# A change to a kernel

A Trainium2 kernel in raw Bass. Each change is traced through the code before it is run; then its result is given, and at the end why.

## The inputs

The reference program's inputs, by name, type and shape:

~~~text
r_item_his: int32 [512, 256]
r_seq_lens: int32 [512]
L0_rec_embedding: float32 [125000, 64]
L0_rec_gate_kernel: float32 [192, 256]
L0_rec_gate_bias: float32 [256]
L0_rec_cand_kernel: float32 [192, 128]
L0_rec_cand_bias: float32 [128]
~~~

## The kernel

This version passes the check below.

~~~python
import concourse.bass as bass
from concourse import mybir
from contextlib import ExitStack
F32 = mybir.dt.float32
F32R = mybir.dt.float32r
BF16 = mybir.dt.bfloat16
I32 = mybir.dt.int32
ALU = mybir.AluOpType
ACT = mybir.ActivationFunctionType
AX = mybir.AxisListType
P = 128
LANES = 2
HALF_STEPS = 2
QUAD_STEPS = 2 * HALF_STEPS
COLS = HALF_STEPS * LANES * P
HOLD = 2.0 ** 100
def gru_kernel(nc, item_his, seq_lens, embedding, gate_kernel, gate_bias, cand_kernel, cand_bias, out):
    B, T = item_his.shape
    N_ITEMS, D = embedding.shape
    H = cand_bias.shape[0]
    GROUPS = B // P
    assert GROUPS == 4 and H == P and 2 * D == P
    STEPS = 2 * T + 4 * QUAD_STEPS
    MASK_BLOCKS = -(-STEPS // P)
    REC = T + 2
    MAX_TURN = T // QUAD_STEPS + 1
    MAX_QUADS = MAX_TURN + T // QUAD_STEPS
    TURN_BITS = MAX_TURN.bit_length()
    QUAD_SHIFT = QUAD_STEPS.bit_length() - 1
    TURN_BLOCKS = -(-(MAX_QUADS + 2) // P)
    sorted_dram = nc.dram_tensor("sorted_dram", [B, REC], I32, kind="Internal").ap()
    ended_dram = nc.dram_tensor("ended_dram", [MASK_BLOCKS * P, LANES * P], BF16, kind="Internal").ap()
    turn_dram = nc.dram_tensor("turn_dram", [TURN_BLOCKS * P, LANES * P], I32, kind="Internal").ap()
    ctx = ExitStack()
    with ctx:
        def sb(name, shape, dt):
            return ctx.enter_context(nc.sbuf_tensor(name, shape, dt))
        def pb(name):
            return ctx.enter_context(nc.psum_tensor(name, [P, COLS], F32))
        def sem(name):
            return ctx.enter_context(nc.semaphore(name))
        len_row_i = sb("len_row_i", [P, B], I32)
        key_row = sb("key_row", [P, B], F32)
        number_row = sb("number_row", [P, B], F32)
        records = sb("records", [P, GROUPS, REC], I32)
        wrap = sb("wrap", [P, GROUPS, T], F32)
        number_col = sb("number_col", [P, GROUPS], F32)
        key_col = sb("key_col", [P, GROUPS], F32)
        above = sb("above", [P, B], F32)
        rank_f = sb("rank_f", [P, GROUPS], F32)
        rank_i = sb("rank_i", [P, GROUPS], I32)
        ranked = sb("ranked", [P, GROUPS, REC], I32)
        items = sb("items", [P, LANES, STEPS], I32)
        shifted = sb("shifted", [P, LANES, STEPS], I32)
        turn_col = sb("turn_col", [P, LANES], I32)
        turn_col_1 = sb("turn_col_1", [P, LANES], I32)
        turn_col_f = sb("turn_col_f", [P, LANES], F32)
        turn_bits = sb("turn_bits", [P, TURN_BITS, LANES], I32)
        before_turn = sb("before_turn", [P, LANES, T], I32)
        upper = sb("upper", [P, GROUPS], F32)
        mirror = sb("mirror", [P, GROUPS], F32)
        len_f = sb("len_f", [P, GROUPS], F32)
        diag = sb("diag", [P, GROUPS, P], F32)
        ones = sb("ones", [P, P], F32)
        zeros = sb("zeros", [P, P], F32)
        ident = sb("ident", [P, P], F32)
        len_row = sb("len_row", [P, GROUPS, P], F32)
        len_up = sb("len_up", [P, GROUPS, P], I32)
        quad_row = sb("quad_row", [P, GROUPS, P], I32)
        turn_row = sb("turn_row", [P, LANES, P], F32)
        turn_step = sb("turn_step", [P, LANES, P], F32)
        column_quads = sb("column_quads", [P, LANES, P], F32)
        most = sb("most", [P, 1], F32)
        counts = sb("counts", [P, 1], I32)
        second_end = sb("second_end", [P, LANES, P], F32)
        step_col = sb("step_col", [P, MASK_BLOCKS], F32)
        in_first = sb("in_first", [P, LANES, P], F32)
        in_second = sb("in_second", [P, LANES, P], F32)
        past_turn = sb("past_turn", [P, LANES, P], F32)
        ended = sb("ended", [P, MASK_BLOCKS, LANES * P], BF16)
        turns = sb("turns", [P, TURN_BLOCKS, LANES * P], I32)
        w_x = sb("w_x", [P, 3 * H], F32)
        w_x_hi = sb("w_x_hi", [P, 3 * H], F32R)
        w_x_lo = sb("w_x_lo", [P, 3 * H], F32R)
        w_h = sb("w_h", [P, 3 * H], F32)
        bias_row = sb("bias_row", [1, 3 * H], F32)
        bias_rest = sb("bias_rest", [1, 2, 3 * H], F32)
        bias_part = sb("bias_part", [1, 4, 3 * H], BF16)
        bias_w = sb("bias_w", [4, 3 * H], BF16)
        turn_now = sb("turn_now", [P, LANES, P], I32)
        item_now = [sb(f"item_now{j}", [P, 4], I32) for j in range(2)]
        x_raw = [sb(f"x_raw{j}", [P, 4, D], F32) for j in range(2)]
        x_split = [sb(f"x_split{j}", [P, 4, 2, D], F32) for j in range(2)]
        x_parts = [sb(f"x_parts{j}", [P, COLS], F32R) for j in range(2)]
        aux = [sb(f"aux{j}", [4, COLS], BF16) for j in range(2)]
        h = [sb(f"h{l}", [P, P], F32) for l in range(LANES)]
        r_gate = [sb(f"r_gate{l}", [P, P], F32) for l in range(LANES)]
        u_gate = [sb(f"u_gate{l}", [P, P], F32) for l in range(LANES)]
        rh = [sb(f"rh{l}", [P, P], F32) for l in range(LANES)]
        fresh = [sb(f"fresh{l}", [P, P], F32) for l in range(LANES)]
        kept = [sb(f"kept{l}", [P, P], F32) for l in range(LANES)]
        cand = [sb(f"cand{l}", [P, P], F32) for l in range(LANES)]
        first_final = [sb(f"first_final{l}", [P, P], F32) for l in range(LANES)]
        final_rows = sb("final_rows", [P, GROUPS, H], F32)
        RC = [[pb(f"RC{l}{j}") for j in range(2)] for l in range(LANES)]
        U = [pb(f"U{l}") for l in range(LANES)]
        xT = [pb(f"xT{j}") for j in range(2)]
        s_in_len = sem("in_len")
        s_in_his = sem("in_his")
        s_in_w = sem("in_w")
        s_in_bias = sem("in_bias")
        s_bias_rows = sem("bias_rows")
        s_const = sem("const")
        s_pool = sem("pool_chain")
        s_dve = sem("dve_chain")
        s_weights = sem("weights_ready")
        s_rank = sem("rank_ready")
        s_scattered = sem("scattered")
        s_ranked = sem("ranked_landed")
        s_diag = sem("diag_ready")
        s_lens = sem("lens_spread")
        s_counts = sem("counts_ready")
        s_items = sem("items_ready")
        s_ended = sem("ended_ready")
        s_ended_out = sem("ended_stored")
        s_aux = sem("aux_ready")
        s_item_now = sem("item_now_ready")
        s_item_seen = sem("item_now_seen")
        s_x = [sem(f"x_landed{j}") for j in range(2)]
        s_end = [sem(f"ended_landed{j}") for j in range(2)]
        s_xT = sem("xT_ready")
        s_hi = sem("hi_ready")
        s_lo = sem("lo_ready")
        s_parts = sem("x_parts_ready")
        s_xu = sem("x_update_done")
        s_h = [sem(f"h_ready{l}") for l in range(LANES)]
        s_rpre = [sem(f"r_pre{l}") for l in range(LANES)]
        s_upre = [sem(f"u_pre{l}") for l in range(LANES)]
        s_cpre = [sem(f"c_pre{l}") for l in range(LANES)]
        s_r = [sem(f"r_gate{l}") for l in range(LANES)]
        s_u = [sem(f"u_gate{l}") for l in range(LANES)]
        s_c = [sem(f"c_ready{l}") for l in range(LANES)]
        s_rh = [sem(f"rh_ready{l}") for l in range(LANES)]
        s_kept = [sem(f"kept_ready{l}") for l in range(LANES)]
        s_fresh = [sem(f"fresh_ready{l}") for l in range(LANES)]
        s_zeroed = sem("turned_zeroed")
        s_turns = sem("turns_ready")
        s_turns_out = sem("turns_stored")
        s_turn = sem("turn_landed")
        s_turn_seen = sem("turn_seen")
        s_final = sem("final_transposed")
        s_rows = sem("final_rows_ready")
        s_act = sem("act_table")
        s_out = sem("out_stored")
        s_loads_over = sem("loads_over")
        block = ctx.enter_context(nc.Block())
        def pair(lane):
            return slice(lane * HALF_STEPS * P, (lane + 1) * HALF_STEPS * P)
        def r_col(step):
            return slice(step * P, (step + 1) * P)
        def c_col(step):
            return r_col(HALF_STEPS + step)
        def quads(eng):
            eng.wait_ge(s_counts, 1)
            return eng.value_load(counts[0:1, 0:1], min_val=1, max_val=MAX_QUADS)
        @block.sync
        def _(sp):
            lens_1 = seq_lens.rearrange("(o b) -> o b", o=1)
            sp.dma_start(len_row_i[:, :], lens_1.to_broadcast([P, B])).then_inc(s_in_len, 16)
            sp.dma_start(records[:, :, T], seq_lens.rearrange("(p g) -> p g", g=GROUPS),
                         allow_slow_non_contiguous=True).then_inc(s_in_len, 16)
            sp.dma_start(records[:, :, 0:T], item_his.rearrange("(p g) t -> p g t", g=GROUPS)).then_inc(s_in_his, 16)
            for half in range(2):
                rows = slice(half * D, half * D + D)
                sp.dma_start(w_x[rows, 0:2 * H], gate_kernel[0:D, :]).then_inc(s_in_w, 16)
                sp.dma_start(w_x[rows, 2 * H:3 * H], cand_kernel[0:D, :]).then_inc(s_in_w, 16)
            sp.dma_start(w_h[:, 0:2 * H], gate_kernel[D:D + H, :]).then_inc(s_in_w, 16)
            sp.dma_start(w_h[:, 2 * H:3 * H], cand_kernel[D:D + H, :]).then_inc(s_in_w, 16)
            sp.dma_start(bias_row[:, 0:2 * H], gate_bias.rearrange("(o b) -> o b", o=1)).then_inc(s_in_bias, 16)
            sp.dma_start(bias_row[:, 2 * H:3 * H], cand_bias.rearrange("(o b) -> o b", o=1)).then_inc(s_in_bias, 16)
            sp.wait_ge(s_weights, 2)
            for row in range(4):
                sp.dma_start(bias_w[row:row + 1, :], bias_part[0:1, row, :]).then_inc(s_bias_rows, 16)
            sp.wait_ge(s_scattered, 16 * GROUPS)
            sp.dma_start(ranked[:, :, :], sorted_dram.rearrange("(g p) c -> p g c", p=P)).then_inc(s_ranked, 16)
            for blk in range(MASK_BLOCKS):
                sp.wait_ge(s_ended, blk + 1)
                sp.dma_start(ended_dram[blk * P:(blk + 1) * P, :], ended[:, blk, :]).then_inc(s_ended_out, 16)
            sp.wait_ge(s_ended_out, 16 * MASK_BLOCKS)
            for blk in range(TURN_BLOCKS):
                sp.wait_ge(s_turns, blk + 1)
                sp.dma_start(turn_dram[blk * P:(blk + 1) * P, :], turns[:, blk, :]).then_inc(s_turns_out, 16)
            sp.wait_ge(s_turns_out, 16 * TURN_BLOCKS)
            n = quads(sp)
            def load_turn(quad):
                row = turn_dram[bass.ds(quad, 1), :]
                sp.dma_start(turn_now[:, :, :].rearrange("p l b -> p (l b)"),
                             row.to_broadcast([P, LANES * P])).then_inc(s_turn, 16)
            def load_ended(j, first_step):
                rows = ended_dram[bass.ds(first_step, HALF_STEPS), :].rearrange("s (l b) -> l s b", l=LANES)
                sp.dma_start(aux[j][3:4, :].rearrange("o (l s b) -> o l s b", l=LANES, b=P),
                             rows.unsqueeze(0)).then_inc(s_end[j], 16)
            sp.wait_ge(s_aux, 1)
            load_ended(0, 0)
            load_ended(1, HALF_STEPS)
            load_turn(1)
            with sp.Fori(0, n) as q:
                for j in range(2):
                    sp.wait_ge(s_xu, 2 * q + j + 1)
                    load_ended(j, q * QUAD_STEPS + QUAD_STEPS + j * HALF_STEPS)
                sp.wait_ge(s_zeroed, q + 1)
                load_turn(q + 2)
            sp.wait_ge(s_end[0], 16 * n + 16)
            sp.wait_ge(s_end[1], 16 * n + 16)
            sp.wait_ge(s_turn, 16 * n + 16)
            sp.sem_inc(s_loads_over, 1)
        @block.gpsimd
        def _(pool):
            nc.gpsimd.iota(number_row[:, :], pattern=[[1, B]], base=0, channel_multiplier=0,
                           allow_small_or_imprecise_dtypes=True).then_inc(s_const, 1)
            nc.gpsimd.iota(number_col[:, :], pattern=[[1, GROUPS]], base=0, channel_multiplier=GROUPS,
                           allow_small_or_imprecise_dtypes=True).then_inc(s_const, 1)
            nc.gpsimd.iota(records[:, :, T + 1], pattern=[[1, GROUPS]], base=0,
                           channel_multiplier=GROUPS).then_inc(s_const, 1)
            nc.gpsimd.memset(ident[:, :], 0.0).then_inc(s_pool, 1)
            pool.wait_ge(s_pool, 1)
            nc.gpsimd.affine_select(out=ident[:, :], in_=ident[:, :], compare_op=ALU.not_equal, fill=1.0,
                                    base=0, pattern=[[-1, P]], channel_multiplier=1).then_inc(s_const, 1)
            nc.gpsimd.memset(zeros[:, :], 0.0)
            nc.gpsimd.memset(ones[:, :], 1.0).then_inc(s_const, 1)
            nc.gpsimd.iota(step_col[:, :], pattern=[[P, MASK_BLOCKS]], base=0, channel_multiplier=1,
                           allow_small_or_imprecise_dtypes=True).then_inc(s_const, 1)
            for j in range(2):
                last = nc.gpsimd.memset(aux[j][:, :], 1.0)
            last.then_inc(s_aux, 1)
            pool.wait_ge(s_rank, 1)
            for g in range(GROUPS):
                pool.indirect_dma_start(sorted_dram[:, :], bass.IndirectOffsetOnAxis(rank_i[:, g:g + 1], 0),
                                        records[:, g, :], None).then_inc(s_scattered, 16)
            pool.wait_ge(s_items, 1)
            n = quads(pool)
            def gather(j, k, first_step):
                now = nc.gpsimd.tensor_copy(item_now[j][:, :].rearrange("p (l s) -> p l s", l=LANES),
                                            items[:, :, bass.ds(first_step, HALF_STEPS)])
                now.then_inc(s_item_now, 1)
                pool.wait_ge(s_item_now, k + 1)
                pool.sem_inc(s_item_seen, 1)
                for c in range(4):
                    pool.indirect_dma_start(x_raw[j][:, c, :], None, embedding[:, :],
                                            bass.IndirectOffsetOnAxis(item_now[j][:, c:c + 1], 0)).then_inc(s_x[j], 16)
            gather(0, 0, 0)
            gather(1, 1, HALF_STEPS)
            pool.wait_ge(s_lo, 1)
            gather(0, 2, 2 * HALF_STEPS)
            with pool.Fori(0, n) as q:
                for j in range(2):
                    pool.wait_ge(s_lo, 2 * q + j + 2)
                    gather(1 - j, 2 * q + j + 3, q * QUAD_STEPS + (j + 3) * HALF_STEPS)
            for g in range(GROUPS):
                pool.wait_ge(s_rows, g + 1)
                pool.indirect_dma_start(out[:, :], bass.IndirectOffsetOnAxis(ranked[:, g, T + 1:T + 2], 0),
                                        final_rows[:, g, :], None).then_inc(s_out, 16)
            pool.wait_ge(s_out, 16 * GROUPS)
        @block.tensor
        def _(pe):
            pe.wait_ge(s_diag, GROUPS)
            for g in range(GROUPS):
                last = nc.tensor.matmul(xT[1][:, g * P:(g + 1) * P], ones[:, :], diag[:, g, :], start=True, stop=True)
            last.then_inc(s_lens, 1)
            pe.wait_ge(s_bias_rows, 64)
            pe.wait_ge(s_weights, 1)
            n = quads(pe)
            def transposes(j, k):
                pe.wait_ge(s_lo, k + 1)
                for c in range(4):
                    rows = x_split[j][:, c, :, :].rearrange("b t d -> b (t d)")
                    last = nc.tensor.transpose(xT[j][:, c * P:(c + 1) * P], rows, ident[:, :])
                last.then_inc(s_xT, 1)
            def x_side(out_cols, gate, lane, j, start):
                w = slice(gate * H, (gate + 1) * H)
                nc.tensor.matmul(out_cols, w_x_hi[:, w], x_parts[j][:, pair(lane)], start=start, stop=False,
                                 skip_group_check=True)
                nc.tensor.matmul(out_cols, w_x_lo[:, w], x_parts[j][:, pair(lane)], start=False, stop=False,
                                 skip_group_check=True)
                return nc.tensor.matmul(out_cols, bias_w[:, w], aux[j][:, pair(lane)], start=False, stop=False,
                                        skip_group_check=True)
            def x_reset(j, lane):
                return x_side(RC[lane][j][:, 0:HALF_STEPS * P], 0, lane, j, True)
            def x_candidate(j, lane):
                return x_side(RC[lane][j][:, HALF_STEPS * P:], 2, lane, j, False)
            def x_update(j, lane):
                return x_side(U[lane][:, 0:HALF_STEPS * P], 1, lane, j, True)
            def x_wait(j, k, ended_landed):
                pe.wait_ge(s_parts, LANES * k + LANES)
                pe.wait_ge(s_end[j], ended_landed)
            def recur(out_cols, gate, operand):
                w = slice(gate * H, (gate + 1) * H)
                return nc.tensor.matmul(out_cols, w_h[:, w], operand, start=False, stop=True, skip_group_check=True)
            def reset(j, step, lane, s):
                pe.wait_ge(s_h[lane], s + 1)
                recur(RC[lane][j][:, r_col(step)], 0, h[lane][:, :]).then_inc(s_rpre[lane], 1)
            def update(step, lane):
                recur(U[lane][:, r_col(step)], 1, h[lane][:, :]).then_inc(s_upre[lane], 1)
            def candidate(j, step, lane, s):
                pe.wait_ge(s_rh[lane], s + 1)
                recur(RC[lane][j][:, c_col(step)], 2, rh[lane][:, :]).then_inc(s_cpre[lane], 1)
            transposes(0, 0)
            transposes(1, 1)
            x_wait(0, 0, 16)
            for l in range(LANES):
                x_reset(0, l)
                x_candidate(0, l)
            with pe.Fori(0, n) as q:
                for j in range(2):
                    i = 1 - j
                    k = 2 * q + j
                    s = q * QUAD_STEPS + j * HALF_STEPS
                    reset(j, 0, 0, s)
                    x_update(j, 0)
                    update(0, 0)
                    transposes(j, k + 2)
                    candidate(j, 0, 0, s)
                    reset(j, 0, 1, s)
                    x_update(j, 1).then_inc(s_xu, 1)
                    update(0, 1)
                    x_wait(i, k + 1, (q + j + 1) * 16)
                    x_reset(i, 0)
                    candidate(j, 0, 1, s)
                    reset(j, 1, 0, s + 1)
                    update(1, 0)
                    x_candidate(i, 0)
                    x_reset(i, 1)
                    candidate(j, 1, 0, s + 1)
                    reset(j, 1, 1, s + 1)
                    update(1, 1)
                    x_candidate(i, 1)
                    candidate(j, 1, 1, s + 1)
            for l in range(LANES):
                pe.wait_ge(s_h[l], n * QUAD_STEPS + 1)
            pe.wait_ge(s_parts, LANES * (2 * n + 2))
            for g, state in enumerate((first_final[0], first_final[1], h[0], h[1])):
                nc.tensor.transpose(xT[1][:, g * P:(g + 1) * P], state[:, :], ident[:, :]).then_inc(s_final, 1)
        @block.scalar
        def _(act):
            def high_part(j, k, landed, transposed):
                act.wait_ge(s_x[j], landed)
                act.wait_ge(s_xT, transposed)
                nc.scalar.copy(x_split[j][:, :, 0, :].bitcast(F32R), x_raw[j][:, :, :]).then_inc(s_hi, 1)
            def operand(j, lane, k):
                act.wait_ge(s_xT, k + 1)
                nc.scalar.copy(x_parts[j][:, pair(lane)], xT[j][:, pair(lane)]).then_inc(s_parts, 1)
            def reset(j, step, lane, s):
                act.wait_ge(s_rpre[lane], s + 1)
                nc.scalar.activation(r_gate[lane][:, :], RC[lane][j][:, r_col(step)], ACT.Sigmoid).then_inc(s_r[lane], 1)
            def update(step, lane, s):
                act.wait_ge(s_upre[lane], s + 1)
                nc.scalar.activation(u_gate[lane][:, :], U[lane][:, r_col(step)], ACT.Sigmoid).then_inc(s_u[lane], 1)
            def candidate(j, step, lane, s):
                act.wait_ge(s_cpre[lane], s + 1)
                nc.scalar.activation(cand[lane][:, :], RC[lane][j][:, c_col(step)], ACT.Tanh).then_inc(s_c[lane], 1)
            act.wait_ge(s_const, 5)
            nc.scalar.activation(r_gate[0][:, 0:1], ones[:, 0:1], ACT.Sigmoid).then_inc(s_act, 1)
            n = quads(act)
            high_part(0, 0, 64, 0)
            high_part(1, 1, 64, 0)
            high_part(0, 2, 128, 1)
            for k in range(2):
                for lane in range(LANES):
                    operand(k, lane, k)
            with act.Fori(0, n) as q:
                for j in range(2):
                    s = q * QUAD_STEPS + j * HALF_STEPS
                    for step in range(HALF_STEPS):
                        for lane in range(LANES):
                            reset(j, step, lane, s + step)
                            update(step, lane, s + step)
                            if step == 0 and lane == 0:
                                high_part(1 - j, 2 * q + j + 3, (q + j + 2) * 64, 2 * q + j + 2)
                            candidate(j, step, lane, s + step)
                            if step == 1:
                                operand(j, lane, 2 * q + j + 2)
        @block.vector
        def _(dve):
            chain = [0]
            def link(ins):
                chain[0] += 1
                ins.then_inc(s_dve, 1)
                dve.wait_ge(s_dve, chain[0])
            dve.wait_ge(s_in_len, 32)
            dve.wait_ge(s_const, 3)
            top = float(T)
            for g_len, g_num, key in ((len_row_i[:, :], number_row[:, :], key_row[:, :]),
                                      (records[:, :, T], number_col[:, :], key_col[:, :])):
                link(nc.vector.tensor_scalar(key, g_len, top, 0.0, ALU.min, ALU.max))
                if g_len.shape[1] == GROUPS:
                    link(nc.vector.tensor_copy(records[:, :, T], key))
                link(nc.vector.scalar_tensor_tensor(key, key, float(B), g_num, ALU.mult, ALU.subtract))
            for g in range(GROUPS):
                link(nc.vector.tensor_scalar(above[:, :], key_row[:, :], key_col[:, g:g + 1], None, ALU.is_gt,
                                             ALU.add, accum_out=rank_f[:, g:g + 1]))
            link(nc.vector.tensor_scalar(upper[:, :], rank_f[:, :], float(B // 2), None, ALU.is_ge))
            link(nc.vector.tensor_scalar(mirror[:, :], rank_f[:, :], -2.0, float(B + B // 2 - 1), ALU.mult, ALU.add))
            link(nc.vector.tensor_tensor(mirror[:, :], mirror[:, :], upper[:, :], ALU.mult))
            link(nc.vector.tensor_tensor(rank_i[:, :], rank_f[:, :], mirror[:, :], ALU.add))
            dve.wait_ge(s_in_his, 16)
            his = records[:, :, 0:T]
            link(nc.vector.tensor_scalar(wrap[:, :, :], his, 0.0, float(N_ITEMS), ALU.is_lt, ALU.mult))
            link(nc.vector.tensor_tensor(wrap[:, :, :], wrap[:, :, :], his, ALU.add))
            link(nc.vector.tensor_scalar(his, wrap[:, :, :], 0.0, float(N_ITEMS - 1), ALU.max, ALU.min))
            nc.vector.memset(items[:, :, :].rearrange("p l s -> p (l s)"), 0).then_inc(s_rank, 1)
            dve.wait_ge(s_rank, 1)
            dve.wait_ge(s_in_w, 96)
            link(nc.vector.tensor_copy(w_x_hi[:, :], w_x[:, :]))
            nc.vector.tensor_tensor(w_x_lo[:, :], w_x[:, :], w_x_hi[:, :].bitcast(F32),
                                    ALU.subtract).then_inc(s_weights, 1)
            dve.wait_ge(s_in_bias, 32)
            link(nc.vector.memset(bias_part[0:1, 3, :], 0.0))
            link(nc.vector.memset(bias_part[0:1, 3, H:2 * H], HOLD))
            link(nc.vector.tensor_copy(bias_part[0:1, 0, :], bias_row[:, :]))
            link(nc.vector.tensor_tensor(bias_rest[:, 0, :], bias_row[:, :], bias_part[0:1, 0, :], ALU.subtract))
            link(nc.vector.tensor_copy(bias_part[0:1, 1, :], bias_rest[:, 0, :]))
            link(nc.vector.tensor_tensor(bias_rest[:, 1, :], bias_rest[:, 0, :], bias_part[0:1, 1, :], ALU.subtract))
            nc.vector.tensor_copy(bias_part[0:1, 2, :], bias_rest[:, 1, :]).then_inc(s_weights, 1)
            dve.wait_ge(s_ranked, 16)
            dve.wait_ge(s_const, 6)
            link(nc.vector.tensor_copy(len_f[:, :], ranked[:, :, T]))
            for g in range(GROUPS):
                nc.vector.tensor_scalar(diag[:, g, :], ident[:, :], len_f[:, g:g + 1], None,
                                        ALU.mult).then_inc(s_diag, 1)
            link(nc.vector.tensor_scalar(turn_col_1[:, :], ranked[:, 0:LANES, T], QUAD_SHIFT, None,
                                         ALU.logical_shift_right))
            link(nc.vector.tensor_scalar(turn_col[:, :], turn_col_1[:, :], 1.0, None, ALU.add))
            link(nc.vector.tensor_scalar(turn_col_f[:, :], turn_col[:, :], float(QUAD_STEPS), None, ALU.mult))
            for k in range(TURN_BITS):
                link(nc.vector.tensor_scalar(turn_bits[:, k, :], turn_col[:, :], k, 1,
                                             ALU.logical_shift_right, ALU.bitwise_and))
            dve.wait_ge(s_lens, 1)
            link(nc.vector.tensor_copy(len_row[:, :, :], xT[1][:, :].rearrange("p (g b) -> p g b", g=GROUPS)))
            first, second = slice(0, LANES), slice(LANES, 2 * LANES)
            link(nc.vector.tensor_scalar(len_up[:, first, :], len_row[:, first, :], float(QUAD_STEPS), None, ALU.add))
            link(nc.vector.tensor_scalar(len_up[:, second, :], len_row[:, second, :], float(QUAD_STEPS - 1), None, ALU.add))
            link(nc.vector.tensor_scalar(quad_row[:, :, :], len_up[:, :, :], QUAD_SHIFT, None, ALU.logical_shift_right))
            link(nc.vector.tensor_copy(turn_row[:, :, :], quad_row[:, first, :]))
            link(nc.vector.tensor_tensor(column_quads[:, :, :], turn_row[:, :, :], quad_row[:, second, :], ALU.add))
            link(nc.vector.reduce_max(most[:, :], column_quads[:, :, :], AX.XY))
            nc.vector.tensor_copy(counts[:, :], most[:, :]).then_inc(s_counts, 1)
            n = quads(dve)
            to = [shifted, items]
            if TURN_BITS % 2 == 0:
                to.reverse()
            link(nc.vector.memset(to[0][:, :, :].rearrange("p l s -> p (l s)"), 0))
            link(nc.vector.tensor_copy(to[0][:, :, 0:T], ranked[:, second, 0:T]))
            for k in range(TURN_BITS):
                src, dst = to[k % 2], to[1 - k % 2]
                shift = QUAD_STEPS << k
                reach = min(STEPS, T + 2 * shift)
                link(nc.vector.tensor_copy(dst[:, :, 0:STEPS], src[:, :, 0:STEPS]))
                link(nc.vector.copy_predicated(dst[:, :, shift:reach],
                                               turn_bits[:, k, :].unsqueeze(2).to_broadcast([P, LANES, reach - shift]),
                                               src[:, :, 0:reach - shift]))
            for l in range(LANES):
                link(nc.vector.tensor_scalar(before_turn[:, l, :], number_row[:, 0:T], turn_col_f[:, l:l + 1], None, ALU.is_lt))
            nc.vector.copy_predicated(items[:, :, 0:T], before_turn[:, :, :], ranked[:, first, 0:T]).then_inc(s_items, 1)
            link(nc.vector.tensor_scalar(turn_step[:, :, :], turn_row[:, :, :], float(QUAD_STEPS), None, ALU.mult))
            link(nc.vector.tensor_tensor(second_end[:, :, :], len_row[:, second, :], turn_step[:, :, :], ALU.add))
            for blk in range(MASK_BLOCKS):
                now = step_col[:, blk:blk + 1]
                link(nc.vector.tensor_scalar(in_first[:, :, :], len_row[:, first, :], now, None, ALU.is_gt))
                link(nc.vector.tensor_scalar(in_second[:, :, :], second_end[:, :, :], now, None, ALU.is_gt))
                link(nc.vector.tensor_scalar(past_turn[:, :, :], turn_step[:, :, :], now, None, ALU.is_le))
                link(nc.vector.tensor_tensor(in_second[:, :, :], in_second[:, :, :], past_turn[:, :, :], ALU.mult))
                link(nc.vector.tensor_tensor(in_first[:, :, :], in_first[:, :, :], in_second[:, :, :], ALU.add))
                nc.vector.tensor_scalar(ended[:, blk, :].rearrange("p (l b) -> p l b", l=LANES), in_first[:, :, :],
                                        0.5, None, ALU.is_lt).then_inc(s_ended, 1)
                dve.wait_ge(s_ended, blk + 1)
            for blk in range(TURN_BLOCKS):
                nc.vector.tensor_scalar(turns[:, blk, :].rearrange("p (l b) -> p l b", l=LANES), turn_row[:, :, :],
                                        step_col[:, blk:blk + 1], None, ALU.is_equal).then_inc(s_turns, 1)
            for l in range(LANES):
                link(nc.vector.memset(first_final[l][:, :], 0.0))
            nc.vector.memset(h[0][:, :], 0.0).then_inc(s_h[0], 1)
            link(nc.vector.memset(kept[1][:, :], 0.0))
            nc.vector.memset(fresh[1][:, :], 0.0).then_inc(s_fresh[1], 1)
            def low_part(j, k):
                dve.wait_ge(s_hi, k + 1)
                nc.vector.tensor_tensor(x_split[j][:, :, 1, :], x_raw[j][:, :, :], x_split[j][:, :, 0, :],
                                        ALU.subtract).then_inc(s_lo, 1)
            def reset(lane, s):
                dve.wait_ge(s_r[lane], s + 1)
                nc.vector.tensor_tensor(rh[lane][:, :], r_gate[lane][:, :], h[lane][:, :],
                                        ALU.mult).then_inc(s_rh[lane], 1)
            def keep(lane, s):
                dve.wait_ge(s_u[lane], s + 1)
                nc.vector.tensor_tensor(kept[lane][:, :], u_gate[lane][:, :], h[lane][:, :],
                                        ALU.mult).then_inc(s_kept[lane], 1)
            def turn(lane, s):
                dve.wait_ge(s_h[lane], s + 1)
                dve.wait_ge(s_kept[lane], s + 1)
                dve.sem_inc(s_turn_seen, 1)
                nc.vector.copy_predicated(first_final[lane][:, :], turn_now[:, lane, :], h[lane][:, :])
                return nc.vector.copy_predicated(kept[lane][:, :], turn_now[:, lane, :], zeros[:, :])
            def blend(lane, s):
                dve.wait_ge(s_c[lane], s + 1)
                nc.vector.scalar_tensor_tensor(fresh[lane][:, :], u_gate[lane][:, :], 1.0, cand[lane][:, :],
                                               ALU.subtract, ALU.mult).then_inc(s_fresh[lane], 1)
            def new_state(lane, count):
                dve.wait_ge(s_fresh[lane], count)
                nc.vector.tensor_tensor(h[lane][:, :], kept[lane][:, :], fresh[lane][:, :],
                                        ALU.subtract).then_inc(s_h[lane], 1)
            low_part(0, 0)
            low_part(1, 1)
            low_part(0, 2)
            with dve.Fori(0, n) as q:
                for j in range(2):
                    s0 = q * QUAD_STEPS + j * HALF_STEPS
                    for step in range(HALF_STEPS):
                        s = s0 + step
                        last = j == 1 and step == HALF_STEPS - 1
                        reset(0, s)
                        new_state(1, s + 1)
                        keep(0, s)
                        if last:
                            dve.wait_ge(s_turn, 16 * q + 16)
                            turn(0, s)
                        blend(0, s)
                        reset(1, s)
                        new_state(0, s + 1)
                        keep(1, s)
                        if last:
                            turn(1, s).then_inc(s_zeroed, 1)
                        if step == 0:
                            low_part(1 - j, 2 * q + j + 3)
                        blend(1, s)
            new_state(1, n * QUAD_STEPS + 1)
            dve.wait_ge(s_final, GROUPS)
            for g in range(GROUPS):
                nc.vector.tensor_copy(final_rows[:, g, :], xT[1][:, g * P:(g + 1) * P]).then_inc(s_rows, 1)
_INS = ["r_item_his", "r_seq_lens", "L0_rec_embedding", "L0_rec_gate_kernel", "L0_rec_gate_bias",
        "L0_rec_cand_kernel", "L0_rec_cand_bias"]
def kernel(**inputs):
    import numpy as _np
    import concourse.bacc as _bacc
    from concourse import mybir as _mybir
    from concourse.bass_utils import run_bass_kernel_spmd as _run
    nc = _bacc.Bacc("TRN2", target_bir_lowering=False, num_devices=1)
    arrays, args = {}, []
    for name in _INS:
        a = _np.ascontiguousarray(inputs[name])
        arrays[f"in_{name}_dram"] = a
        args.append(nc.dram_tensor(f"in_{name}_dram", a.shape, _mybir.dt.from_np(a.dtype), kind="ExternalInput").ap())
    shape = (inputs["r_item_his"].shape[0], inputs["L0_rec_cand_bias"].shape[0])
    args.append(nc.dram_tensor("out_0_dram", shape, _mybir.dt.float32, kind="ExternalOutput").ap())
    gru_kernel(nc, *args)
    r = _run(nc, [arrays], core_ids=[0])
    return r.results[0]["out_0_dram"]
~~~

## The check

Each version is built for the chip and then run in the instruction-level simulator with its race detector on. The run must end, and the outputs must be finite and agree with the reference within bounds. A version can fail by a data race, a semaphore race, a deadlock, NaN or inf, wrong values, a read of memory that it has not written, or a refusal by the build. The simulator fills memory that was never written with NaN and refuses most reads of bytes that still belong to an earlier tile. The race detector takes semaphore waits and drains, with what follows from them, as order. Queue order serves between TensorE's matmuls and transposes, except in the row-tile case below; on another engine it does not order a compute instruction's write after an earlier compute instruction's read, whatever the distance. It also counts as data races, when nothing orders them, two engines on one PSUM bank and 32-partition quadrant, reads included; two matmuls from different row tiles of one tiling mode into one bank and quadrant; and two Pool instructions in which different Q7 cores both read or both write the same 16 partitions, the cores being counted from each operand's start partition. A wait on an engine's compute instruction covers its earlier compute instructions. Most reads of SBUF or PSUM bytes last written under another tensor's name are refused, padding included.

## Change 1, to the kernel above

~~~diff
--- before.py
+++ after.py
@@ -270,12 +270,11 @@
             pe.wait_ge(s_bias_rows, 64)
             pe.wait_ge(s_weights, 1)
             n = quads(pe)
-            def transposes(j, k):
-                pe.wait_ge(s_lo, k + 1)
-                for c in range(4):
+            def transposes(j, lane):
+                for c in range(lane * HALF_STEPS, (lane + 1) * HALF_STEPS):
                     rows = x_split[j][:, c, :, :].rearrange("b t d -> b (t d)")
                     last = nc.tensor.transpose(xT[j][:, c * P:(c + 1) * P], rows, ident[:, :])
-                last.then_inc(s_xT, 1)
+                return last
             def x_side(out_cols, gate, lane, j, start):
                 w = slice(gate * H, (gate + 1) * H)
                 nc.tensor.matmul(out_cols, w_x_hi[:, w], x_parts[j][:, pair(lane)], start=start, stop=False,
@@ -304,36 +303,41 @@
             def candidate(j, step, lane, s):
                 pe.wait_ge(s_rh[lane], s + 1)
                 recur(RC[lane][j][:, c_col(step)], 2, rh[lane][:, :]).then_inc(s_cpre[lane], 1)
-            transposes(0, 0)
-            transposes(1, 1)
+            for k in range(2):
+                pe.wait_ge(s_lo, k + 1)
+                transposes(k, 0)
+                transposes(k, 1).then_inc(s_xT, 1)
             x_wait(0, 0, 16)
             for l in range(LANES):
                 x_reset(0, l)
                 x_candidate(0, l)
+            reset(0, 0, 0, 0)
             with pe.Fori(0, n) as q:
                 for j in range(2):
                     i = 1 - j
                     k = 2 * q + j
                     s = q * QUAD_STEPS + j * HALF_STEPS
-                    reset(j, 0, 0, s)
                     x_update(j, 0)
                     update(0, 0)
-                    transposes(j, k + 2)
                     candidate(j, 0, 0, s)
+                    x_wait(i, k + 1, (q + j + 1) * 16)
+                    x_reset(i, 0)
                     reset(j, 0, 1, s)
                     x_update(j, 1).then_inc(s_xu, 1)
                     update(0, 1)
-                    x_wait(i, k + 1, (q + j + 1) * 16)
-                    x_reset(i, 0)
+                    pe.wait_ge(s_lo, k + 3)
+                    transposes(j, 0)
+                    reset(j, 1, 0, s + 1)
                     candidate(j, 0, 1, s)
-                    reset(j, 1, 0, s + 1)
                     update(1, 0)
-                    x_candidate(i, 0)
+                    transposes(j, 1).then_inc(s_xT, 1)
                     x_reset(i, 1)
                     candidate(j, 1, 0, s + 1)
+                    x_candidate(i, 0)
                     reset(j, 1, 1, s + 1)
                     update(1, 1)
                     x_candidate(i, 1)
+                    reset(i, 0, 0, s + 2)
                     candidate(j, 1, 1, s + 1)
             for l in range(LANES):
                 pe.wait_ge(s_h[l], n * QUAD_STEPS + 1)
@@ -367,18 +371,27 @@
             for k in range(2):
                 for lane in range(LANES):
                     operand(k, lane, k)
+            reset(0, 0, 0, 0)
             with act.Fori(0, n) as q:
                 for j in range(2):
+                    i = 1 - j
+                    k = 2 * q + j
                     s = q * QUAD_STEPS + j * HALF_STEPS
-                    for step in range(HALF_STEPS):
-                        for lane in range(LANES):
-                            reset(j, step, lane, s + step)
-                            update(step, lane, s + step)
-                            if step == 0 and lane == 0:
-                                high_part(1 - j, 2 * q + j + 3, (q + j + 2) * 64, 2 * q + j + 2)
-                            candidate(j, step, lane, s + step)
-                            if step == 1:
-                                operand(j, lane, 2 * q + j + 2)
+                    update(0, 0, s)
+                    candidate(j, 0, 0, s)
+                    reset(j, 0, 1, s)
+                    update(0, 1, s)
+                    reset(j, 1, 0, s + 1)
+                    candidate(j, 0, 1, s)
+                    update(1, 0, s + 1)
+                    operand(j, 0, k + 2)
+                    candidate(j, 1, 0, s + 1)
+                    operand(j, 1, k + 2)
+                    reset(j, 1, 1, s + 1)
+                    update(1, 1, s + 1)
+                    high_part(i, k + 3, (q + j + 2) * 64, k + 2)
+                    reset(i, 0, 0, s + 2)
+                    candidate(j, 1, 1, s + 1)
         @block.vector
         def _(dve):
             chain = [0]
@@ -478,9 +491,8 @@
                                         step_col[:, blk:blk + 1], None, ALU.is_equal).then_inc(s_turns, 1)
             for l in range(LANES):
                 link(nc.vector.memset(first_final[l][:, :], 0.0))
-            nc.vector.memset(h[0][:, :], 0.0).then_inc(s_h[0], 1)
-            link(nc.vector.memset(kept[1][:, :], 0.0))
-            nc.vector.memset(fresh[1][:, :], 0.0).then_inc(s_fresh[1], 1)
+            for l in range(LANES):
+                nc.vector.memset(h[l][:, :], 0.0).then_inc(s_h[l], 1)
             def low_part(j, k):
                 dve.wait_ge(s_hi, k + 1)
                 nc.vector.tensor_tensor(x_split[j][:, :, 1, :], x_raw[j][:, :, :], x_split[j][:, :, 0, :],
@@ -503,35 +515,34 @@
                 dve.wait_ge(s_c[lane], s + 1)
                 nc.vector.scalar_tensor_tensor(fresh[lane][:, :], u_gate[lane][:, :], 1.0, cand[lane][:, :],
                                                ALU.subtract, ALU.mult).then_inc(s_fresh[lane], 1)
-            def new_state(lane, count):
-                dve.wait_ge(s_fresh[lane], count)
+            def new_state(lane, s):
+                dve.wait_ge(s_fresh[lane], s + 1)
                 nc.vector.tensor_tensor(h[lane][:, :], kept[lane][:, :], fresh[lane][:, :],
                                         ALU.subtract).then_inc(s_h[lane], 1)
             low_part(0, 0)
             low_part(1, 1)
             low_part(0, 2)
+            reset(0, 0)
             with dve.Fori(0, n) as q:
                 for j in range(2):
-                    s0 = q * QUAD_STEPS + j * HALF_STEPS
                     for step in range(HALF_STEPS):
-                        s = s0 + step
+                        s = q * QUAD_STEPS + j * HALF_STEPS + step
                         last = j == 1 and step == HALF_STEPS - 1
-                        reset(0, s)
-                        new_state(1, s + 1)
                         keep(0, s)
                         if last:
                             dve.wait_ge(s_turn, 16 * q + 16)
                             turn(0, s)
                         blend(0, s)
+                        new_state(0, s)
                         reset(1, s)
-                        new_state(0, s + 1)
                         keep(1, s)
                         if last:
                             turn(1, s).then_inc(s_zeroed, 1)
-                        if step == 0:
+                        if j != step:
                             low_part(1 - j, 2 * q + j + 3)
+                        reset(0, s + 1)
                         blend(1, s)
-            new_state(1, n * QUAD_STEPS + 1)
+                        new_state(1, s)
             dve.wait_ge(s_final, GROUPS)
             for g in range(GROUPS):
                 nc.vector.tensor_copy(final_rows[:, g, :], xT[1][:, g * P:(g + 1) * P]).then_inc(s_rows, 1)
~~~

### Trace

1. The hunks.
- PE `transposes`: split per lane (`xT[j]` columns 0:256 or 256:512); the `s_lo` wait and `s_xT` increment move to the caller.
- PE loop: `reset(0, 0, 0, 0)` moves before the loop and `reset(i, 0, 0, s + 2)` goes at the end. `x_wait`, `x_reset(i, 0)` and the transposes move. Touches `RC`, `U`, `xT`, `x_parts`, `aux`.
- ACT loop: unrolled by hand, with the same early reset; `operand` comes earlier, `high_part` later.
- DVE setup: both `h` are zeroed; the `kept[1]` and `fresh[1]` seeds go.
- DVE loop: `new_state` waits for `s + 1`; `reset(0, s + 1)` runs ahead; `low_part` runs when `j != step`; the tail `new_state` goes.

2. Prologue counts. PE makes `s_xT` 2. ACT makes `s_hi` 3 and `s_parts` 4. DVE makes `s_lo` 3 and `s_h` 1 per lane. Pool's loop gathers at q=0 wait for `s_lo >= 2` and `s_lo >= 3`, so gathers 3 and 4 need nothing from the loops. The early resets chain: PE waits `s_h[0] >= 1`, ACT `s_rpre[0] >= 1`, DVE `s_r[0] >= 1`, giving `s_rh[0]` = 1. `s_fresh[1]` starts at 0 and `blend(1, 0)` brings it to 1, which `new_state(1, 0)` wants. `kept[1]` and `fresh[1]` are written by `keep(1, 0)` and `blend(1, 0)` before that read.

3. Trip q=0, j=0 (k=0, s=0, i=1).
- PE `update(0, 0)` and `candidate(0,0,0,0)` run. `x_wait(1, 1, 16)` needs `s_parts >= 4`, met, and `s_end[1] >= 16`, from SP's prologue.
- `reset(0,0,1,0)` needs `s_h[1] >= 1`, met. `pe.wait_ge(s_lo, 3)` is met.
- `reset(0,1,0,1)` needs `s_h[0] >= 2`. DVE `keep(0,0)`, `blend(0,0)`, `new_state(0,0)` depend only on ACT's first update and candidate, which are fed.
- `candidate(0,0,1,0)` needs `s_rh[1] >= 1` from DVE `reset(1, 0)`, fed by ACT `reset(0,0,1,0)`.
- DVE step 0 has no `low_part` (j == step). `reset(0, 1)` waits on ACT `reset(0,1,0,1)`, fed. `blend(1,0)`, `new_state(1,0)` give `s_h[1]` = 2.
- PE raises `s_xT` to 3; ACT `operand(0, lane, 2)` waits for 3 and `s_parts` reaches 6.
- DVE step 1: `low_part(1, 3)` waits `s_hi >= 4`. ACT `high_part(1, 3, 128, 2)` follows `update(1,1,1)` and needs `s_x[1] >= 128` (gathers 1 and 3) and `s_xT >= 2`. `s_lo` becomes 4.
- PE `reset(1,0,0,2)` needs `s_h[0] >= 3`, from `new_state(0, 1)`, earlier in the same DVE step. The half completes.

4. Trip q=0, j=1 (k=1, s=2, i=0). Here `j != step` holds at step 0, so `low_part(0, 4)` comes in the first step and waits `dve.wait_ge(s_hi, k + 1)`, that is `s_hi >= 5`. Does ACT reach its fifth `high_part` without DVE passing that wait?
- PE runs `x_update(1,0)`, `update(0,0)`, `candidate(1,0,0,2)`. `x_wait(0, 2, 32)` needs `s_parts >= 6`, met, and `s_end[0] >= 32`, loaded after `s_xu >= 1`. `s_lo >= 4` is met.
- PE `reset(1,1,0,3)` needs `s_h[0] >= 4`, from `new_state(0, 2)`, which precedes the `low_part`. `candidate(1,0,1,2)` needs `s_rh[1] >= 3`, from `reset(1, 2)`, also earlier. `s_xT` becomes 4.
- PE then reaches `candidate(j, 1, 0, s + 1)`: `pe.wait_ge(s_rh[lane], s + 1)` with s = 3 means `s_rh[0] >= 4`.
- `s_rh[0]` stands at 3: prologue 1, `reset(0, 1)` 2, `reset(0, 2)` 3. The fourth increment is DVE `reset(0, s + 1)` at s = 2, the line directly after `low_part(1 - j, 2 * q + j + 3)`.
- ACT runs up to `operand(1, 0, 3)`, then `candidate(j, 1, 0, s + 1)` waits `s_cpre[0] >= 4`, which is the blocked PE matmul. `s_hi` is 4.
- The fifth increment of `s_hi` is `high_part(i, k + 3, (q + j + 2) * 64, k + 2)`, four calls further down ACT's stream, and nothing else increments it.

The cycle closes: DVE waits `s_hi >= 5`, ACT waits `s_cpre[0] >= 4`, PE waits `s_rh[0] >= 4`, and that increment sits behind DVE's wait. `n` has `min_val=1`, so every run enters this half.

5. Could a race come before that point? The Trainium skill, PSUM — Partial Sum Buffer, states that two engines on one bank and quadrant collide even at disjoint columns, so each check is per bank.
- `U[0]`: `x_update(1, 0)` follows `reset(1,0,0,2)` with `s_h[0] >= 3`, which follows `keep(0,1)` and its wait `s_u[0] >= 2` on ACT's last read. `update(1, 0)` follows `s_h[0] >= s + 2`, covering the step-0 read. `U[1]` has the same chain through `reset(j, ·, 1, ·)`.
- `RC[0][i]`: at j=1, `x_reset(0, 0)` follows `s_h[0] >= 3`, which covers ACT's candidate read at step 1 through `s_c[0] >= 2`. ACT next reads after `reset(i, 0, 0, s + 2)`, whose increment comes after `x_candidate(i, 0)`.
- `RC[1][i]`: `x_reset(0, 1)` follows `reset(1,0,1,2)` with `s_h[1] >= 3`, covering the old reads.
- Written bits: each `x_reset` (start) precedes its `x_candidate` on the same bank, in PE order.
- `xT[j]`: ACT reads only after the increment on the last transpose. The rewrite of `xT[0]` follows `s_parts >= 4`, and that of `xT[1]` follows `s_parts >= 6`.

6. SBUF reuse before the hang.
- `x_parts[j]`: ACT's `operand` waits on `s_xT`, raised after `x_update(j, 1)`, the last PE reader.
- `x_split[1]`: `high_part` waits `s_xT >= 2`, the transposes that read it.
- `r_gate[0]`: ACT's rewrite follows PE's `s_h[0]` wait, whose increment comes after DVE's `reset(0, s)`. `u_gate` and `cand` are covered by the same `s_h` chain.
- `rh[0]`: DVE's rewrite waits `s_r[0]`, which follows PE `reset`, issued after the `candidate` that read it.
- `h[lane]` in `new_state`: the wait on `s_fresh` covers DVE's earlier `keep` and `reset`. PE's `update` read is covered through `s_u`.
- `kept[0]` rewrite: `keep` waits `s_u[0]`, reached through PE's wait on the previous `new_state`.
- `aux[j]`: SP waits `s_xu`, raised on the last reader.

7. Remaining places. The extra lane-0 reset at step 4n reads `RC[0][0]`, written in the last half by `x_reset(0, 0)`. `s_h[1]` would reach 4n+1 without the tail call. Neither point is reached, and the change adds no allocation or new operand form.

8. Weighing. Steps 5 and 6 close each moved access on a semaphore chain. The cycle of step 4 holds on every schedule at q=0, j=1, step 0, because ACT's `high_part` moved to the end of the half while DVE's `low_part` stays in step 0 for j=1. The forecast is that the run stops with DVE on `s_hi >= 5`, ACT on `s_cpre[0] >= 4` and PE on `s_rh[0] >= 4`.

Verdict before the run: it deadlocks (chance of passing: 2 in 100).

### Result

The version deadlocked.

~~~text
DeadlockException: Deadlock detected!
simulate(): machine quiescent with 34 timeline(s) still parked — deadlock:
  core 0 I-1002: parked on SemWait { wait: SyncWait { sync_type: semaphore, id: 150, ant_name: Some("turned_zeroed"), wait_mode: sem_ge_reg, wait_value: None, wait_reg: Some("SP_tmp_129") }, receive_overhead_ns: 0 }
  core 0 I-1007: parked on SemWait { wait: SyncWait { sync_type: semaphore, id: 127, ant_name: Some("lo_ready"), wait_mode: sem_ge_reg, wait_value: None, wait_reg: Some("Pool_tmp_269") }, receive_overhead_ns: 8 }
  core 0 I-476: parked on SemWait { wait: SyncWait { sync_type: semaphore, id: 144, ant_name: Some("rh_ready0"), wait_mode: sem_ge_reg, wait_value: None, wait_reg: Some("PE_tmp_463") }, receive_overhead_ns: 29 }
[cut]
~~~

## Trying a fix

Step 4 found this cycle. `I-476`, with `PE_tmp_463`, is PE's wait on `rh_ready0`; `lo_ready` stops Pool and `turned_zeroed` SP. ACT's and DVE's lines are cut. `if j != step:` is the fault: `low_part` must follow `reset(0, s + 1)` of step 0 in both halves.

~~~diff
--- before.py
+++ after.py
@@ -539,5 +539,5 @@
                         if last:
                             turn(1, s).then_inc(s_zeroed, 1)
-                        if j != step:
+                        if step == 1:
                             low_part(1 - j, 2 * q + j + 3)
                         reset(0, s + 1)
~~~

Both halves now run `low_part` in step 1, after the `reset` that feeds PE's `candidate(j, 1, 0, s + 1)`, so ACT can reach `high_part`. Each half still adds one to `s_lo`: PE's `k + 3` and Pool's `2 * q + j + 2` were supplied earlier. The new risk is a race or a wrong value in the later trips or the tail, which the deadlock hid; the recounted bank and buffer chains hold there, so a pass is likely. Chance of passing: 90 in 100.

The patched version passed the check.

The passing run confirms the cure: `low_part` now waits behind the `reset` that PE needs. No run bears on a chip, as the patched version was not run on one. It gives up the early `low_part` of the j=1 half. "must follow" holds only for ACT's present order: `high_part` ahead of `candidate(j, 1, 0, s + 1)` would also open the cycle. That ACT's and DVE's lines were printed rests on left-out lines.

## Why change 1 failed

The rule comes from the code: a wait is unsatisfiable when its increment depends on an instruction queued behind that wait.

The original kernel also ran `low_part` in step 0, but its `high_part` came at `step == 0 and lane == 0`, needing nothing behind that `low_part`.

A chip would hang too (not run): the Trainium skill, Debugging Trainium Hangs, names unsatisfiable semaphore waits as a cause of hangs.

The trace in hindsight. Step 4 decided it, and it holds: it took the j=1 half on its own. The message confirms the PE end of the cycle; the DVE and ACT ends rest on the code. The first run reached the deadlock with no race in the printed lines, which agrees with steps 5 and 6 up to that point. The patched version's pass, with the race detector on, carries the moved accesses through the later trips and the tail, which the deadlock had kept out of reach. No second fault showed.

To carry over. When a producer moves later in one engine's unrolled loop, find the consumer's position in each half separately, since a condition such as `j != step` places it differently. Then check that no increment queued behind the consumer's wait is needed, through other engines, to reach the producer.
